# A change to a kernel

A Trainium2 kernel in raw Bass for eight cores. Each change is traced through the code before it is run; then its result is given, and at the end why.

## The inputs

From the reference program:

~~~python
kernel_name = 'mk_seq_preln_d1_jaxref_1024_8910de'
def setup_inputs(seed: int = 0):
    np.random.seed(seed)
    _w = jnp.asarray
    def _L0_attn_setup():
        import math
        import jax, jax.numpy as jnp
        import numpy as np
        N_HEADS = 16
        D_EMBED = 1024
        key = jax.random.key(seed)
        ks = jax.random.split(key, 5)
        b, l, d = (2, 2048, D_EMBED)
        return {'x': jax.random.normal(ks[0], (b, l, d), dtype=jnp.float32), 'w_in': jax.random.normal(ks[1], (3 * d, d), dtype=jnp.float32) * 0.02, 'b_in': jax.random.normal(ks[2], (3 * d,), dtype=jnp.float32) * 0.02, 'w_out': jax.random.normal(ks[3], (d, d), dtype=jnp.float32) * 0.02, 'b_out': jax.random.normal(ks[4], (d,), dtype=jnp.float32) * 0.02}
    _L0_attn_in = _L0_attn_setup()
    def _L0_ffn_setup():
        import jax, jax.numpy as jnp
        import numpy as np
        DIM = 1024
        def _reference_tuple_inner(x, W_r, W_k, W_v, mu_r, mu_k):
            B, T, C = x.shape
            x_prev = jnp.concatenate([jnp.zeros((B, 1, C), x.dtype), x[:, :-1, :]], axis=1)
            xr = mu_r * x + (1.0 - mu_r) * x_prev
            xk = mu_k * x + (1.0 - mu_k) * x_prev
            r = jax.nn.sigmoid(jnp.einsum('btc,dc->btd', xr, W_r))
            k = jnp.einsum('btc,dc->btd', xk, W_k)
            k_act = jnp.square(jax.nn.relu(k))
            out = r * jnp.einsum('btc,dc->btd', k_act, W_v)
            new_state = x[:, -1, :]
            return (out, new_state)
        key = jax.random.key(seed)
        ks = jax.random.split(key, 6)
        B, T, C = (8, 2048, DIM)
        x = jax.random.normal(ks[0], (B, T, C), dtype=jnp.float32)
        s = 1.0 / np.sqrt(C)
        W_r = jax.random.uniform(ks[1], (C, C), jnp.float32, -s, s)
        W_k = jax.random.uniform(ks[2], (C, C), jnp.float32, -s, s)
        W_v = jax.random.uniform(ks[3], (C, C), jnp.float32, -s, s)
        mu_r = jax.random.uniform(ks[4], (C,), jnp.float32)
        mu_k = jax.random.uniform(ks[5], (C,), jnp.float32)
        return {'x': x, 'W_r': W_r, 'W_k': W_k, 'W_v': W_v, 'mu_r': mu_r, 'mu_k': mu_k}
    _L0_ffn_in = _L0_ffn_setup()
    _d = {
        "L0_attn_x": _L0_attn_in["x"],
        "L0_attn_w_in": _L0_attn_in["w_in"],
        "L0_attn_b_in": _L0_attn_in["b_in"],
        "L0_attn_w_out": _L0_attn_in["w_out"],
        "L0_attn_b_out": _L0_attn_in["b_out"],
        "L0_ffn_W_r": _L0_ffn_in["W_r"],
        "L0_ffn_W_k": _L0_ffn_in["W_k"],
        "L0_ffn_W_v": _L0_ffn_in["W_v"],
        "L0_ffn_mu_r": _L0_ffn_in["mu_r"],
        "L0_ffn_mu_k": _L0_ffn_in["mu_k"],
    }
    _x0 = _d["L0_attn_x"]
    _d["L0_attn_x"] = jax.random.normal(jax.random.fold_in(jax.random.key(seed), 1), (16, 2048, 1024), dtype=_x0.dtype)
    del _x0
    return _d
~~~

## The kernel

This version passes the check below. Parts that the changes do not touch are left out, as marked.

~~~python
import numpy as np
import ml_dtypes
import concourse.bass as bass
import concourse.mybir as mybir
from concourse.bass_utils import run_bass_kernel_spmd
from contextlib import ExitStack
F32 = mybir.dt.float32
BF16 = mybir.dt.bfloat16
AF = mybir.ActivationFunctionType
OP = mybir.AluOpType
NH, DH, C, T = 16, 64, 1024, 2048
NCH = 8
NSEQ = 2
NWIN = 8
BIG = 3.0e38
EPS = 1e-5
RT_HALF = 0.7071067811865476
WIDX = {m: 2 * i for i, m in enumerate(("K", "Q", "V", "O", "F", "R", "G"))}
CAST_ORDER = (4, 5, 6, 7, 0, 8, 9, 10, 12, 11, 13, 2, 3, 1)
N_DIRECT = 4
HX, HR = 2, 3
HEAD = 12
def k_slot(s, c):
    return c if s == 0 else (8 + c if c < 4 else c - 4)
def pair_no(w, d, lt):
    return 32 * w + (4 * d + lt if w < 7 else 8 * lt + d)
def pair_of(p):
    w, i = p // 32, p % 32
    return (w, i // 4, i % 4) if w < 7 else (w, i % 8, i // 8)
def window_groups(w):
    at = {i: [] for i in range(64)}
    def put(i, *item):
        at[i].append(item)
    if w == 0:
        for d in range(7):
            for b in range(4):
                put(8 * d + b, "grp", "K", 0, d + 1, b)
            put(8 * d + 4, "grp", "Q", 0, d + 1, 0)
        for d in range(8):
            put(56 + d, "grp", "Q", 1, d, 0)
        for i in range(8):
            put(7 * i + 3, "cast", CAST_ORDER[i])
        for t in range(6):
            put(0, "xl", 16 + t)
        for t in range(16):
            put(3 * t + 2, "ln1", 16 + t)
            put(3 * t + 4, "norm", "ln1", 16 + t)
            if t + 6 < 16:
                put(3 * t + 4, "xl", 22 + t)
    if w > 0:
        post_groups(put, w - 1, 2 if w == 4 else 0)
        if w < 7 and w != 4:
            for d in range(8):
                put(54 + d, "grp", "Q", w + 1, d, 0)
        if w == 1:
            for i in range(5):
                put((14, 22, 30, 38, 44)[i], "cast", CAST_ORDER[8 + i])
            put(0, "hT", HR, 1, 1, w)
            put(8, "hT", 0, 1, 0, w)
            for c in range(4):
                put((8, 9, 18, 19)[c], "grp", "K", 1, c, 1)
                put(20 + c, "grp", "K", 1, c, 0)
            put(26, "hT", 0, 0, 2, w)
        elif w == 2:
            put(24, "cast", CAST_ORDER[13])
            put(0, "hT", HR, 1, 3, w)
            put(8, "hT", 1, 1, 2, w)
            for c in range(4):
                put((8, 9, 18, 19)[c], "grp", "K", 1, c, 3)
                put(20 + c, "grp", "K", 1, c, 2)
            put(26, "hT", 1, 0, 3, w)
        elif w == 3:
            put(8, "hT", 0, 1, 0, w)
        elif w == 4:
            put(0, "hT", HX, 1, 2, w)
            put(0, "hT", HR, 1, 3, w)
            put(8, "hT", 1, 1, 1, w)
            for i, (c, b) in zip((8, 9) + tuple(range(18, 32)),
                                 [(c, b) for b in (2, 3, 0, 1) for c in range(4, 8)]):
                put(i, "grp", "K", 1, c, b)
            for d in range(8):
                put(56 + d, "grp", "Q", 5, d, 0)
        elif w in (5, 6):
            put(8, "hT", (w - 1) % 2, 1, w - 3, w)
# ... lines 85 to 87 left out
    else:
        last_block(put)
    return at
def last_block(put):
    for half in range(2):
        for lt in range(4):
            put(18 + 4 * half + lt, "grp", "V", 7, half, lt)
    for lt in range(3):
        put((20, 36, 52)[lt], "alpha", 7, lt)
        put((36, 38, 53)[lt], "vmul", 7, lt)
    for lt in range(4):
        put((50, 51, 53, 54)[lt], "xload", 7, lt)
    for lt in range(3):
        for half in range(2):
            put(54 + 2 * lt + half, "grp", "O", 7, half, lt)
        put(57 + 2 * lt, "ln2", 7, lt)
        if lt < 2:
            put(59 + 2 * lt, "norm", "ln2", 7, lt)
    put(62, "mixk", 7, 0)
def last_stages(add):
    add(("norm", "ln2", 7, 2))
    add(("alpha", 7, 3))
    add(("vmul", 7, 3))
    add(("mixr", 7, 0))
    add(("mixk", 7, 2))
    add(("mixk", 7, 1))
    for half in range(2):
        add(("grp", "O", 7, half, 3))
    add(("grp", "R", 7, 0, 0))
    add(("ln2", 7, 3))
    add(("norm", "ln2", 7, 3))
    add(("mixr", 7, 1))
    add(("mixr", 7, 2))
    add(("mixk", 7, 3))
    add(("mixr", 7, 3))
    add(("grp", "R", 7, 1, 0))
    for part in range(2):
        for c in range(8):
            add(("grp", "F", 7, c, part))
    for lt in range(1, 4):
        for half in range(2):
            add(("grp", "R", 7, half, lt))
    for half in range(2):
        for lt in range(4):
            add(("grp", "G", 7, half, lt))
def post_groups(put, w, late):
    put(1, "alpha", w)
    for half in range(2):
        for lt in range(4):
            put(4 * half + lt, "grp", "V", w, half, lt)
    for lt in range(4):
        for half in range(2):
            put(10 + 2 * lt + half, "grp", "O", w, half, lt)
        put(12 + 2 * lt, "ln2", w, lt)
        put(14 + 2 * lt, "norm", "ln2", w, lt)
    turn = {0: 20, 1: 20, 3: 24}.get(w, 18)
    for lt in range(4):
        put(max(turn, 15 + 2 * lt), "mixk", w, lt)
    if w == 6:
        late = -1
    for lt in range(4):
        put(27 + late + 2 * lt, "mixr", w, lt)
    for c in range(8):
        put(30 + late + c, "grp", "F", w, c, 0)
    for half in range(2):
        for lt in range(4):
            r_at = 38 + lt if half == 0 else (46, 47, 49, 51)[lt]
            g_at = 42 + lt if half == 0 else (48, 50, 52, 53)[lt]
            put(r_at + late, "grp", "R", w, half, lt)
            put(g_at + late, "grp", "G", w, half, lt)
            put(g_at + late + (1 if w == 6 and half == 1 else 3), "store", w, half, lt)
def build_order():
    order = [("xl", n) for n in range(HEAD)]
    pend = []
    def add(item):
        if item[0] == "grp":
            while pend:
                order.append(("ev",) + pend.pop(0))
            order.append(item)
            pend.append(item[1:])
        else:
            order.append(item)
    for n in range(18):
        if n < 16:
            order.append(("ln1", n))
        if 1 <= n < 17:
            order.append(("norm", "ln1", n - 1))
            if n - 1 + HEAD < 16:
                order.append(("xl", n - 1 + HEAD))
        if n >= 2:
            order.append(("turn", n - 2))
            for at, g in ((5, ("K", 0, 0, 0)), (7, ("Q", 0, 0, 0)), (9, ("K", 0, 0, 1)),
                          (12, ("K", 0, 0, 2)), (15, ("K", 0, 0, 3))):
                if n - 2 == at:
                    add(("grp",) + g)
    for w in range(NWIN):
        at = window_groups(w)
        for i in range(64):
            p, mh = 32 * w + i // 2, i % 2
            order.append(("score", p, mh))
            while pend:
                order.append(("ev",) + pend.pop(0))
            order.append(("rowb", p, mh))
            if mh == 0 and p > 0:
                order.append(("exp", 2 * p - 1))
            if mh == 1:
                order.append(("exp", 2 * p))
            if w > 0 and not any(item[0] == "grp" for item in at[i]):
                order.append(("fill", p))
            for item in at[i]:
                add(item)
    while pend:
        order.append(("ev",) + pend.pop(0))
    order.append(("exp", 511))
    last_stages(add)
    while pend:
        order.append(("ev",) + pend.pop(0))
    return order
IN_ROWS = {("R", 1): 3, ("F", 0): 4, ("F", 1): 5, ("G", 0): 6}
def row_place(r):
    if r < 64:
        return r % 3
    return (3, 1, 2, 0)[r % 4] if r < 496 else (1, 2, 0)[(r - 496) % 3]
def row_of(loc):
    i = (3, row_place(509), row_place(510), row_place(511))[loc - 3]
    return i, max(r for r in range(512) if row_place(r) == i)
def group_weight(kind, a, b, c):
    if kind in ("K", "Q"):
        return WIDX[kind] + b // 4
    if kind == "F":
        return WIDX[kind] + b // 4
    return WIDX[kind] + b
def group_block(kind, a, b, c):
    if kind == "K":
        return (a, c)
    return (a // 4, a % 4)
def plan():
    order = build_order()
    gno, wslot, loads = {}, {}, []
    slots = [[None, -1], [None, -1], [None, -1]]
    hbuf = {(0, b): [b, 0] for b in range(4)}
# ... lines 229 to 231 left out
    mixwait = {}
    for item in order:
        if item[0] == "grp":
            g = len(gno)
            gno[item[1:]] = g
            q = group_weight(*item[1:])
            hit = [i for i in range(3) if slots[i][0] == q]
            if item[2] == 7 and (item[1], group_weight(*item[1:]) % 2) in IN_ROWS:
                i = IN_ROWS[item[1], group_weight(*item[1:]) % 2]
                if all(ld[1] != i for ld in loads):
                    loads.append((q, i, -1))
            elif hit:
                i = hit[0]
            else:
                i = min(range(3), key=lambda j: slots[j][1])
                loads.append((q, i, slots[i][1]))
                slots[i][0] = q
            if i < 3:
                slots[i][1] = g
            n_in_slot = sum(1 for ld in loads if ld[1] == i)
            wslot[item[1:]] = (i, n_in_slot)
            if item[1] in ("K", "Q", "V"):
# ... lines 254 to 272 left out
    by_group = {}
    at_row = {i: n for n, (q, i, g) in enumerate(loads) if i >= 3}
    for n, (q, i, g) in enumerate(loads):
        if g >= 0:
            by_group.setdefault(g, []).append(n)
    g = -1
    for item in order:
        out.append(item)
        if item == ("ln1", 9):
            out.append(("wload", 0))
        if item == ("ln1", 12):
            out.append(("wload", 1))
        if item == ("score", 2, 0):
# ... lines 286 to 288 left out
        if item == ("vmul", 7, 3):
            out.append(("wload", at_row[4]))
            out.append(("wload", at_row[5]))
        if item == ("norm", "ln2", 7, 3):
            out.append(("wload", at_row[6]))
            out.append(("wload", len(loads) - 1))
        if item[0] == "grp":
            g += 1
            for n in by_group.get(g, []):
                if n < len(loads) - 1:
                    out.append(("wload", n))
    return out, gno, wslot, loads, hwait, hready, mixwait
def build_program():
    nc = bass.Bass("TRN2", target_bir_lowering=False)
    x_in = nc.dram_tensor("x_in", [NSEQ, T, C], F32, kind="ExternalInput")
    wpk = nc.dram_tensor("wpk", [14, 128, 4096], F32, kind="ExternalInput")
    cols_in = nc.dram_tensor("cols_in", [128, 48], F32, kind="ExternalInput")
    ident_in = nc.dram_tensor("ident_in", [128, 128], BF16, kind="ExternalInput")
    out_tm = nc.dram_tensor("out_tm", [NSEQ, T, C], F32, kind="ExternalOutput")
    hscr = nc.dram_tensor("hscr", [NSEQ, T, C], BF16, kind="Internal")
    wscr = nc.dram_tensor("wscr", [14, 128, 4096], BF16, kind="Internal")
    bscr = nc.dram_tensor("bscr", [3, 2048], BF16, kind="Internal")
    ctx = ExitStack()
    A = ctx.enter_context
    def sb(name, cols, dt):
        return A(nc.sbuf_tensor(name, [128, cols], dt))
    kb = sb("kb", 12 * 2048, BF16)
    qb = sb("qb", 9 * 512, BF16)
    srow = sb("srow", 3 * 2048, F32)
    wbuf = sb("wbuf", 3 * 4096, BF16)
    hts = [sb("hT0", 4096, BF16), sb("hT1", 4096, BF16), sb("xkT", 4096, BF16), sb("xrT", 4096, BF16)]
    xkT, xrT = hts[HX], hts[HR]
# ... lines 321 to 328 left out
    opb = sb("opb", 4 * 512, BF16)
    ident = sb("ident", 128, BF16)
    bias3 = sb("bias3", 2048, BF16)
    ones3 = sb("ones3", 128, BF16)
# ... lines 333 to 338 left out
    rz = sb("rz", 64, F32)
    alpha = sb("alpha", 128, F32)
    nm = sb("nm", 8, F32)
    st = sb("st", 4 * 12, F32)
    mv = sb("mv", 4 * 2, F32)
    rs_t = sb("rs_t", 4 * 4, F32)
    half_neg = sb("half_neg", 1, F32)
    sg = [A(nc.psum_tensor("sg%d" % i, [128, 1024], F32)) for i in range(3)]
    pacc = [A(nc.psum_tensor("pacc%d" % i, [128, 512], F32)) for i in range(2)]
    order, gno, wslot, loads, hwait, hready, mixwait = plan()
    def sem(name):
        return A(nc.semaphore(name))
    s_const = sem("cols_loaded")
    s_bpart = sem("bias_part")
    s_bst = sem("bias_stored")
    s_bias = sem("bias_loaded")
    s_w0 = [sem("w_first%d" % i) for i in range(2)]
    s_turn = sem("tile_turned")
    s_tv = sem("turned_out_dve")
    s_ta = sem("turned_out_act")
    s_d7 = sem("last_diff_made")
    s_m7 = sem("last_scaled_made")
# ... lines 361 to 375 left out
    BF = [sem("bank_free0"), sem("bank_free1")]
# ... lines 377 to 394 left out
    s_fin = sem("sum_made")
    s_ini = sem("init_made")
    block = A(nc.Block())
    def ev(g):
        return BF[g % 2], g // 2 + 1
    norm_no, tr_cnt, st_cnt = {}, {}, {}
    ntr, nst = [0] * 4, [0] * 8
    hb_free, tr_of, st_of = {}, {}, {}
    for item in order:
        if item[0] in ("ln1", "ln2"):
            n = len(norm_no)
            norm_no[item] = n
            hb_free[n] = ntr[n % 4]
            if item[0] == "ln2":
                ntr[n % 4] += 1
                tr_of[n] = ntr[n % 4]
            if item[0] == "ln1" and item[1] >= 8:
                nst[n % 8] += 1
                st_of[n] = nst[n % 8]
    x_cnt, xs_n = {}, [0] * 6
    for item in order:
        if item[0] == "xl":
            if item[1] < 16:
                x_cnt[item] = (item[1] % HEAD, item[1] // HEAD + 1)
# ... lines 419 to 422 left out
        elif item[0] == "xload":
            xs_n[2 + item[2]] += 1
            x_cnt[item] = (2 + item[2], xs_n[2 + item[2]])
    n_direct = [sum(1 for ld in loads[:N_DIRECT] if ld[1] == i) for i in range(7)]
    def ln1_x(n):
        i, cnt = x_cnt[("xl", n)]
        return (head_x[i], s_head[i], 16 * cnt) if n < 16 else (xs[i][:, :], s_x[i], 16 * cnt)
    def row_buf(i):
        return x_ln[:, :] if i == 3 else srow[:, i * 2048:(i + 1) * 2048]
    def w_place(loc):
        return wbuf[:, loc * 4096:(loc + 1) * 4096] if loc < 3 else row_buf(row_of(loc)[0]).bitcast(BF16)
    def w_cols(label, m):
        o = (label[2] % 4) * 1024 + m * 128
        return w_place(wslot[label][0])[:, o:o + 128]
    def w_rows(label, m):
        return w_place(wslot[label][0])[:, m * 512:(m + 1) * 512]
    def s_full(r):
        return row_buf(row_place(r))
    def s_rows(r, mh):
        return s_full(r)[:, mh * 1024:(mh + 1) * 1024]
    row_free, last_row = {}, {}
    for r in range(512):
        row_free[r] = last_row.get(row_place(r), -1)
        last_row[row_place(r)] = r
    def turned(n):
        return sg[n % 3][:, 0:512].bitcast(BF16)
    def hb_tile(n):
        if 8 <= n < 32:
            return kb[:, 16384 + (n % 8) * 1024:16384 + (n % 8 + 1) * 1024]
        return hb[:, (n % 4) * 1024:(n % 4 + 1) * 1024]
    def tb(i):
        return tmp[:, i * 512:(i + 1) * 512]
    def tr(w, k):
        return tb(k % 4) if w < 6 else tb((k + 2) % 4)
    def h2(hf, lt, shift):
        o = 16 + lt * 128 + shift
        return h2T.rearrange("p (m c) -> p m c", m=8)[:, 4 * hf:4 * hf + 4, o:o + 128]
    def tile3(t, hf, lt):
        return t.rearrange("p (m c) -> p m c", m=8)[:, 4 * hf:4 * hf + 4, lt * 128:(lt + 1) * 128]
    def v7(k):
        return kb[:, 4 * 2048 + k * 1024:4 * 2048 + (k + 1) * 1024].bitcast(F32)
    def last_t(hf):
        return v7(3 + 4 * hf).rearrange("p (m c) -> p m c", m=4)
    def opt_of(w):
        return optT if w < 7 else hts[0]
    def f_cols(w, part):
        return (0, 512) if w < 7 else ((0, 384) if part == 0 else (384, 512))
    def tmix(w, hf):
        t = opb[:, hf * 1024:(hf + 1) * 1024].bitcast(F32) if w < 6 else tb(2 + hf)
        return t.rearrange("p (m c) -> p m c", m=4)
    def ob(w, k):
        return tb(k % 4) if w < 6 else tb(k % 2)
    def mu3(o, hf):
        return cols[:, o + 4 * hf:o + 4 * hf + 4].unsqueeze(2).to_broadcast([128, 4, 128])
    def fvt(i):
        return fv[:, i * 512:(i + 1) * 512]
    @block.tensor
    def _(e):
        done = 0
        for item in order:
            kind = item[0]
            if kind == "fill":
                w, d, lt = pair_of(item[1])
                e.wait_ge(*ev(done - 2))
                for m in range(6):
                    e.matmul(pacc[done % 2][:, :], ident[:, :], kb[:, k_slot(w // 4, d) * 2048:k_slot(w // 4, d) * 2048 + 512],
                             start=True, stop=True)
            elif kind == "score":
                _, p, mh = item
                w, d, lt = pair_of(p)
                if lt == 0:
                    need = [gno[("K", w // 4, d, 2 * mh)], gno[("K", w // 4, d, 2 * mh + 1)], gno[("Q", w, d, 0)]]
                    for g in need:
                        e.wait_ge(*ev(g))
                n = 2 * p + mh
                if n > 0:
                    e.wait_ge(s_row, 2 * n - 1)
                qo = ((8 * w + d) % 9) * 512 + lt * 128
                ko = k_slot(w // 4, d) * 2048 + mh * 1024
                for h in range(2):
                    for ab in range(2):
                        r0 = ab * 64
                        mm = e.matmul(sg[(2 * n + ab) % 3][:, h * 512:(h + 1) * 512],
                                      qb[r0:r0 + 64, qo:qo + 128],
                                      kb[r0:r0 + 64, ko + h * 512:ko + (h + 1) * 512],
                                      start=True, stop=True, tile_position=(r0, 0))
                        if h == 1:
                            mm.then_inc(s_sc, 1)
            elif kind == "turn":
                n = item[1]
                if n == 0:
                    e.wait_ge(s_const, 32)
                e.wait_ge(s_norm, n + 1)
                if n >= 3:
                    k = n - 3
                    e.wait_ge(s_ta if k % 2 else s_tv, k // 2 + 1)
                for m in range(8):
                    mm = e.transpose(turned(n)[:, m * 128:(m + 1) * 128],
                                     hb_tile(n)[:, m * 128:(m + 1) * 128], ident[:, :])
                mm.then_inc(s_turn, 1)
            elif kind == "grp":
                label = item[1:]
                what, a, b, c = label
                g = gno[label]
                done = g + 1
                i, n = wslot[label]
                if g < 5:
                    e.wait_ge(s_w0[i], 16)
                elif n <= n_direct[i]:
                    e.wait_ge(s_wd[i], 16 * n)
                else:
                    e.wait_ge(s_w[i], 16 * (n - n_direct[i]))
                if what in ("K", "Q", "V"):
                    buf, nh = hready[label]
                    if nh == 0:
                        e.wait_ge(s_tv, 2 * buf + 2)
                        e.wait_ge(s_ta, 2 * buf + 2)
                    else:
                        e.wait_ge(s_hT[buf], 16 * nh)
# ... lines 542 to 555 left out
                if g >= 2:
                    e.wait_ge(*ev(g - 2))
                f0, f1 = f_cols(a, c) if what == "F" else (0, 512)
                po = pacc[g % 2][:, 0:f1 - f0]
                if what in ("V", "O"):
                    if g == gno[("V", 0, 0, 0)]:
                        e.wait_ge(s_bias, 16)
                        e.wait_ge(s_ini, 3)
                    bc = (0 if what == "V" else 1024) + b * 512
                    e.matmul(po, ones3[0:3, :], bias3[0:3, bc:bc + 512], start=True, stop=False)
                for m in range(8):
                    if what in ("K", "Q"):
# ... lines 568 to 576 left out
    def _(e):
        for item in order:
            kind = item[0]
            if kind in ("score", "rowb"):
                _, p, mh = item
                n = 2 * p + mh
                for ab in ((0,) if kind == "score" else (1,)):
                    r = 2 * p + ab
                    e.wait_ge(s_sc, 2 * n + ab + 1)
                    col = nm[:, (r % 4) * 2 + mh:(r % 4) * 2 + mh + 1]
                    src = sg[(2 * n + ab) % 3][:, :]
                    if mh == 0:
                        if row_free[r] >= 0:
                            e.wait_ge(s_exp, row_free[r] + 1)
# ... lines 591 to 594 left out
                    else:
                        e.wait_ge(s_row, 4 * p + ab + 1)
                        e.tensor_scalar(s_rows(r, 1), src, 1.0, nm[:, (r % 4) * 2:(r % 4) * 2 + 1],
                                        op0=OP.mult, op1=OP.min, accum_out=col).then_inc(s_row, 1)
            elif kind in ("ln1", "ln2"):
                n = norm_no[item]
                j = n % 4
                if kind == "ln1":
                    src, sem_x, cnt = ln1_x(item[1])
                    e.wait_ge(sem_x, cnt)
                else:
# ... lines 606 to 608 left out
                    else:
                        e.wait_ge(*ev(gno[("O", w, 0, lt)]))
                        e.wait_ge(*ev(gno[("O", w, 1, lt)]))
                    src = xr_[lt]
                if n >= 4:
# ... lines 614 to 617 left out
                e.bn_aggr(mv[:, 2 * j:2 * j + 2], st[:, j * 12:(j + 1) * 12]).then_inc(s_mv, 1)
            elif kind == "turn" and item[1] % 2 == 0:
                n = item[1]
                e.wait_ge(s_turn, n + 1)
                e.tensor_copy(hts[n // 4].rearrange("p (m c) -> p m c", m=8)[:, :, (n % 4) * 128:(n % 4 + 1) * 128],
                              turned(n).rearrange("p (m c) -> p m c", m=8)).then_inc(s_tv, 1)
            elif kind == "mixk" and item[1] == 7 and item[2] >= 2:
                _, w, lt = item
# ... lines 626 to 651 left out
            elif kind == "vmul" and item[2] == 3:
                e.wait_ge(s_al, 22)
                for half in range(2):
                    e.wait_ge(*ev(gno[("V", 7, half, 3)]))
                    if half == 0:
                        for j in range(4):
                            e.wait_ge(s_opt[j], 32 * 8 if j < 3 else 32 * 7)
                    al = alpha[:, 64 + 48 + 8 * half:64 + 48 + 8 * half + 8]
                    t3 = v7(4 * half + 3).rearrange("p (h d) -> p h d", h=8)
                    o3 = opb[:, (2 + half) * 512:(3 + half) * 512].rearrange("p (h d) -> p h d", h=8)
                    e.tensor_tensor(o3, t3, al.unsqueeze(2).to_broadcast([128, 8, 64]), op=OP.mult).then_inc(s_vp7, 1)
            elif kind == "alpha" and item[1] == 7:
                lt = item[2]
                e.wait_ge(s_exp, 448 + 16 * (lt + 1))
# ... lines 666 to 669 left out
                e.wait_ge(s_al, 14 + 2 * lt + 1)
                e.tensor_tensor(alpha[:, zo:zo + 16], zb[:, zo:zo + 16], rz[:, 16 * lt:16 * lt + 16],
                                op=OP.mult).then_inc(s_al, 1)
            elif kind == "alpha":
                w = item[1]
                e.wait_ge(s_exp, 64 * (w + 1))
                if w >= 2:
                    e.wait_ge(s_vp, 8 * (w - 1))
                z = zb[:, (w % 2) * 64:(w % 2) * 64 + 64]
                e.reciprocal(rz[:, :], z).then_inc(s_al, 1)
                e.wait_ge(s_al, 2 * w + 1)
                e.tensor_tensor(alpha[:, (w % 2) * 64:(w % 2) * 64 + 64], z, rz[:, :],
                                op=OP.mult).then_inc(s_al, 1)
            elif kind == "ev":
                label = item[1:]
                what, a, b, c = label
                g = gno[label]
                if what == "O" and a == 7 and c == 3:
                    e.wait_ge(s_x[x_cnt[("xload", a, c)][0]], 16 * x_cnt[("xload", a, c)][1])
                    e.wait_ge(s_grp, g + 1)
                    xh = xr_[c][:, b * 512:(b + 1) * 512]
                    e.tensor_tensor(xh, pacc[g % 2][:, :], xh, op=OP.add).then_inc(BF[g % 2], 1)
                elif what == "G" and a == 7:
                    k = 4 * b + c
                    e.wait_ge(*ev(gno[("R", a, b, c)]))
                    e.wait_ge(s_grp, g + 1)
                    e.scalar_tensor_tensor(v7(k), v7(k), 1.0, pacc[g % 2][:, :],
                                           op0=OP.add, op1=OP.mult).then_inc(BF[g % 2], 1)
                    e.wait_ge(*ev(g))
                    xh = xr_[c][:, b * 512:(b + 1) * 512]
                    e.tensor_tensor(xh, v7(k), xh, op=OP.add).then_inc(s_fin7, 1)
    @block.scalar
    def _(e):
        e.wait_ge(s_const, 32)
        e.wait_ge(s_ini, 2)
        for item in order:
            kind = item[0]
            if kind == "exp":
                r = item[1]
                p, ab = r // 2, r % 2
                w, d, lt = pair_of(p)
                e.wait_ge(s_row, 4 * p + 3 + ab)
                zc = (w % 2) * 64 + lt * 16 + 2 * d + ab
                e.activation(s_full(r), s_full(r), AF.Exp,
                             bias=nm[:, (r % 4) * 2 + 1:(r % 4) * 2 + 2], scale=-1.0,
                             accum_out=zb[:, zc:zc + 1]).then_inc(s_exp, 1)
            elif kind == "turn" and item[1] % 2 == 1:
                n = item[1]
                e.wait_ge(s_turn, n + 1)
                e.activation(hts[n // 4].rearrange("p (m c) -> p m c", m=8)[:, :, (n % 4) * 128:(n % 4 + 1) * 128],
                             turned(n).rearrange("p (m c) -> p m c", m=8), AF.Copy).then_inc(s_ta, 1)
            elif kind == "norm":
                n = norm_no[item[1:]]
                j = n % 4
                src = ln1_x(item[2])[0] if item[1] == "ln1" else xr_[item[3]]
                if 4 <= n < 8:
                    e.wait_ge(s_turn, n - 3)
                elif 16 <= n < 24:
                    e.wait_ge(s_turn, n - 7)
                    e.wait_ge(s_hst[n % 8], 16 * st_of[n - 8])
                elif 24 <= n < 32:
                    e.wait_ge(s_hst[n % 8], 16 * st_of[n - 8])
                elif n >= 36:
                    e.wait_ge(s_tr[j], 16 * hb_free[n])
                e.wait_ge(s_rstd, 3 * n + 3)
                e.activation(hb_tile(n), src[:, :], AF.Identity,
                             bias=rs_t[:, 4 * j + 2:4 * j + 3], scale=rs_t[:, 4 * j + 1:4 * j + 2]).then_inc(s_norm, 1)
            elif kind == "ev":
                label = item[1:]
                what, a, b, c = label
                g = gno[label]
                if what == "K":
# ... lines 742 to 747 left out
                    o = k_slot(a, b) * 2048 + c * 512
                    e.activation(kb[:, o:o + 512], pacc[g % 2][:, :], AF.Identity,
                                 bias=cols[:, b:b + 1]).then_inc(BF[g % 2], 1)
                elif what == "Q":
# ... lines 752 to 754 left out
                    e.wait_ge(s_grp, g + 1)
                    e.activation(qb[:, (n % 9) * 512:(n % 9 + 1) * 512], pacc[g % 2][:, :], AF.Identity,
                                 bias=bq8[:, b:b + 1], scale=-0.125).then_inc(BF[g % 2], 1)
                elif what == "V":
# ... lines 759 to 765 left out
                    e.wait_ge(s_grp, g + 1)
                    e.activation(tb(k % 4) if a < 7 else v7(k), pacc[g % 2][:, :], AF.Copy).then_inc(BF[g % 2], 1)
                elif what == "O" and (a < 7 or c < 3):
                    k = 2 * c + b
# ... lines 770 to 777 left out
                    e.wait_ge(s_grp, g + 1)
                    e.activation(ob(a, k), pacc[g % 2][:, :], AF.Copy).then_inc(BF[g % 2], 1)
                elif what == "F":
                    k = 8 * c + b
                    if k < 4 and a < 6:
                        e.wait_ge(s_oa, 8 * a + k + 5)
                    elif k < 2:
                        e.wait_ge(s_oa, 8 * (a + 1) if a < 7 else 62)
                    else:
                        e.wait_ge(s_ka, 8 * a + k - (3 if a < 6 else 1))
                    e.wait_ge(s_grp, g + 1)
                    f0, f1 = f_cols(a, c)
                    e.activation(ob(a, k)[:, 0:f1 - f0], pacc[g % 2][:, 0:f1 - f0], AF.Relu,
                                 scale=RT_HALF).then_inc(BF[g % 2], 1)
                elif what == "G" and a < 7:
                    n = 8 * a + 4 * b + c
                    if n >= 2:
                        e.wait_ge(s_gu, n - 1)
                    e.wait_ge(s_grp, g + 1)
                    e.activation(fvt(n % 2), pacc[g % 2][:, :], AF.Copy).then_inc(BF[g % 2], 1)
                elif what == "R":
                    k = 4 * b + c
                    if a == 7 and c < 3:
                        e.wait_ge(s_vp, 62)
                    elif a == 7:
                        e.wait_ge(s_xr7, 4)
                    elif k >= 4:
                        e.wait_ge(s_fin, 8 * a + k - 3)
                    elif a < 6:
                        e.wait_ge(s_ka, 8 * a + k + 5)
                    else:
                        if k < 2:
                            e.wait_ge(s_xr, 8 * (a + 1))
                        e.wait_ge(s_ka, 8 * (a + 1))
                    e.wait_ge(s_grp, g + 1)
                    e.activation(tr(a, k) if a < 7 else v7(k), pacc[g % 2][:, :], AF.Tanh, scale=0.5).then_inc(BF[g % 2], 1)
    @block.gpsimd
    def _(e):
        for n in range(2):
            q, i, g = loads[n]
            e.dma_start(wbuf[:, i * 4096:i * 4096 + 1024], wpk[q, :, 0:1024]).then_inc(s_w0[i], 16)
        e.memset(half_neg[:, :], -0.5).then_inc(s_ini, 1)
        e.memset(bass.AP(h2T, 15, [[8 * 528, 128], [528, 8]]), 0.0).then_inc(s_prev, 1)
        e.wait_ge(s_const, 32)
        e.tensor_scalar(bq8[:, :], cols[:, 8:16], -0.125, None, op0=OP.mult).then_inc(s_ini, 1)
        for item in order:
            kind = item[0]
            if item == ("xl", 22):
                e.memset(ones3[:, :], 1.0).then_inc(s_ini, 1)
                rest = cols[:, 32:48]
                for i in range(3):
                    part = bpart[:, 16 * i:16 * (i + 1)]
                    e.tensor_copy(part, rest).then_inc(s_bpart, 1)
                    e.wait_ge(s_bpart, 2 * i + 1)
                    if i < 2:
                        left = brest[:, 16 * i:16 * (i + 1)]
                        e.tensor_tensor(left, rest, part, op=OP.subtract).then_inc(s_bpart, 1)
                        e.wait_ge(s_bpart, 2 * i + 2)
                        rest = left
            if kind == "wload" and item[1] < 2:
                q, i, g = loads[item[1]]
                e.dma_start(wbuf[:, i * 4096 + 1024:(i + 1) * 4096], wpk[q, :, 1024:4096]).then_inc(s_wd[i], 16)
            elif kind == "wload" and item[1] < N_DIRECT:
                q, i, g = loads[item[1]]
                if g >= 0:
                    e.wait_ge(s_grp, g + 1)
                e.dma_start(wbuf[:, i * 4096:(i + 1) * 4096], wpk[q, :, :]).then_inc(s_wd[i], 16)
            elif kind == "cast":
                q = item[1]
                e.dma_start(wscr[q, :, :], wpk[q, :, :]).then_inc(s_cast[q], 16)
            elif kind in ("ln1", "ln2"):
                n = norm_no[item]
                j = n % 4
                if n == 0:
                    e.wait_ge(s_ini, 2)
                if n >= 4:
                    e.wait_ge(s_norm, n - 3)
                e.wait_ge(s_mv, n + 1)
                e.tensor_scalar(rs_t[:, 4 * j:4 * j + 1], mv[:, 2 * j + 1:2 * j + 2], float(EPS), None,
                                op0=OP.add).then_inc(s_rstd, 1)
                e.wait_ge(s_rstd, 3 * n + 1)
                e.tensor_tensor(rs_t[:, 4 * j + 1:4 * j + 2], rs_t[:, 4 * j:4 * j + 1], half_neg[:, :],
                                op=OP.pow).then_inc(s_rstd, 1)
                e.wait_ge(s_rstd, 3 * n + 2)
                e.tensor_scalar(rs_t[:, 4 * j + 2:4 * j + 3], mv[:, 2 * j:2 * j + 1], rs_t[:, 4 * j + 1:4 * j + 2], -1.0,
                                op0=OP.mult, op1=OP.mult).then_inc(s_rstd, 1)
            elif kind == "vmul" and item[2] < 3:
                _, w, lt = item
                e.wait_ge(s_al, 14 + 2 * lt + 2)
                for half in range(2):
                    k, n = 4 * half + lt, 56 + 2 * lt + half
                    e.wait_ge(*ev(gno[("V", 7, half, lt)]))
                    if lt < 2:
                        e.wait_ge(s_opt[n % 4], 32 * 7)
                    else:
                        e.wait_ge(s_opt[0], 32 * 7 + 16 * (half + 1))
                    al = alpha[:, 64 + 16 * lt + 8 * half:64 + 16 * lt + 8 * half + 8]
                    t3 = v7(k).rearrange("p (h d) -> p h d", h=8)
                    o3 = opb[:, (n % 4) * 512:(n % 4 + 1) * 512].rearrange("p (h d) -> p h d", h=8)
# ... lines 877 to 909 left out
            elif kind == "mixr" and (item[1] < 7 or item[2] < 2):
# ... lines 911 to 923 left out
                if lt == 3:
# ... lines 925 to 928 left out
                    else:
                        e.tensor_copy(first, bass.AP(h2T, 527, [[8 * 528, 128], [528, 8]])).then_inc(s_prev, 1)
            elif kind == "ev":
                label = item[1:]
                what, a, b, c = label
                g = gno[label]
                if what == "V" and a < 7:
                    k = 4 * b + c
                    if k == 0:
                        e.wait_ge(s_al, 2 * a + 2)
                        if a > 0:
                            e.wait_ge(s_xr, 8 * a)
                    e.wait_ge(*ev(g))
                    n = 8 * a + k
                    if n >= 4:
                        pn = n - 4
                        e.wait_ge(s_opt[pn % 4], 16 * (2 * (pn // 8) + (pn % 8) // 4 + 1))
                    al = alpha[:, (a % 2) * 64 + c * 16 + 8 * b:(a % 2) * 64 + c * 16 + 8 * b + 8]
                    t3 = tb(k % 4).rearrange("p (h d) -> p h d", h=8)
                    o3 = opb[:, (n % 4) * 512:(n % 4 + 1) * 512].rearrange("p (h d) -> p h d", h=8)
                    e.tensor_tensor(o3, t3, al.unsqueeze(2).to_broadcast([128, 8, 64]),
                                    op=OP.mult).then_inc(s_vp, 1)
                elif what == "O" and (a < 7 or c < 3):
                    if b == 0:
                        e.wait_ge(s_x[x_cnt[("xload", a, c)][0]], 16 * x_cnt[("xload", a, c)][1])
                    e.wait_ge(*ev(g))
                    xh = xr_[c][:, b * 512:(b + 1) * 512]
                    e.tensor_tensor(xh, ob(a, 2 * c + b), xh, op=OP.add).then_inc(s_oa, 1)
                elif what == "F":
                    e.wait_ge(*ev(g))
                    if b == 0 and c == 0:
                        e.wait_ge(s_grp, gno[("O", a, 1, 3) if a < 7 else ("G", 6, 1, 3)] + 1)
# ... lines 961 to 963 left out
                elif what == "G" and a < 7:
                    k = 4 * b + c
                    e.wait_ge(*ev(gno[("R", a, b, c)]))
                    e.wait_ge(*ev(g))
                    xh = xr_[c][:, b * 512:(b + 1) * 512]
                    n = 8 * a + k
# ... lines 970 to 975 left out
    def _(e):
        e.dma_start(cols[:, :], cols_in[:, :]).then_inc(s_const, 16)
        e.dma_start(ident[:, :], ident_in[:, :]).then_inc(s_const, 16)
        for item in order:
            kind = item[0]
            if kind == "xl":
                n = item[1]
                i, cnt = x_cnt[item]
# ... lines 984 to 1002 left out
            elif kind == "wload" and item[1] >= N_DIRECT:
                q, i, g = loads[item[1]]
                e.wait_ge(s_cast[q], 16)
                if i >= 3:
# ... lines 1007 to 1009 left out
                e.dma_start(w_place(i), wscr[q, :, :]).then_inc(s_w[i], 16)
            elif kind == "norm" and item[1] == "ln1":
                n = item[2]
                s, t = n // 16, n % 16
# ... lines 1014 to 1018 left out
            elif kind == "hT":
                _, buf, s, b, _w = item
                g, cnt = hwait[item]
                for j in range(4):
                    n = norm_no[("ln1", 16 * s + 4 * b + j)]
                    e.wait_ge(s_hst[n % 8], 16 * st_of[n])
                e.wait_ge(s_grp, g + 1)
                e.dma_start_transpose(hts[buf].rearrange("p (m c) -> p m c", m=8)[:, :, :],
                                      hscr[s, b * 512:(b + 1) * 512, :]).then_inc(s_hT[buf], 16)
            elif kind == "norm":
                _, _l, w, lt = item
                n = norm_no[item[1:]]
# ... lines 1031 to 1081 left out
def _halves(MT):
    return [MT[:, h * 512:(h + 1) * 512].reshape(8, 128, 512).transpose(1, 0, 2).reshape(128, 4096)
            for h in range(2)]
# ... lines 1085 to 1093 left out
    wpk = np.empty((14, 128, 4096), np.float32)
# ... lines 1095 to 1106 left out
    return dict(wpk=wpk, cols_in=cols, ident_in=np.eye(128, dtype=ml_dtypes.bfloat16))
def kernel(**inputs):
    x = np.asarray(inputs["L0_attn_x"], np.float32)
    shared = _host_prep(inputs)
    nc = build_program()
    in_maps = []
    for core in range(8):
        m = dict(shared)
        m["x_in"] = np.ascontiguousarray(x[core * NSEQ:(core + 1) * NSEQ])
        in_maps.append(m)
    res = run_bass_kernel_spmd(nc, in_maps, core_ids=list(range(8)))
    return np.concatenate([r["out_tm"] for r in res.results], axis=0).astype(np.float32)
# ... lines 1119 to 1122 left out
~~~

## The check

Each version is built for the chip and then run in the instruction-level simulator with its race detector on. The run must end, and the outputs must be finite and agree with the reference within bounds. A version can fail by a data race, a semaphore race, a deadlock, NaN or inf, wrong values, a read of memory that it has not written, or a refusal by the build. The simulator fills memory that was never written with NaN and refuses most reads of bytes that still belong to an earlier tile.

## Change 1, to the kernel above

~~~diff
--- before.py
+++ after.py
@@ -40,7 +40,7 @@
             put(56 + d, "grp", "Q", 1, d, 0)
         for i in range(8):
             put(7 * i + 3, "cast", CAST_ORDER[i])
-        for t in range(6):
+        for t in range(2, 6):
             put(0, "xl", 16 + t)
         for t in range(16):
             put(3 * t + 2, "ln1", 16 + t)
@@ -167,24 +167,31 @@
             pend.append(item[1:])
         else:
             order.append(item)
-    for n in range(18):
+    for n in range(19):
         if n < 16:
             order.append(("ln1", n))
         if 1 <= n < 17:
             order.append(("norm", "ln1", n - 1))
             if n - 1 + HEAD < 16:
                 order.append(("xl", n - 1 + HEAD))
-        if n >= 2:
-            order.append(("turn", n - 2))
+            if n - 1 in (7, 8):
+                order.append(("xl", n + 8))
+        if n >= 3:
+            if n == 3:
+                order.append(("warm", 12))
+            order.append(("turn", n - 3))
+            order.append(("warm", 6))
             for at, g in ((5, ("K", 0, 0, 0)), (7, ("Q", 0, 0, 0)), (9, ("K", 0, 0, 1)),
-                          (12, ("K", 0, 0, 2)), (15, ("K", 0, 0, 3))):
-                if n - 2 == at:
+                          (12, ("K", 0, 0, 2))):
+                if n - 3 == at:
                     add(("grp",) + g)
     for w in range(NWIN):
         at = window_groups(w)
         for i in range(64):
             p, mh = 32 * w + i // 2, i % 2
             order.append(("score", p, mh))
+            if p == 0 and mh == 0:
+                add(("grp", "K", 0, 0, 3))
             while pend:
                 order.append(("ev",) + pend.pop(0))
             order.append(("rowb", p, mh))
@@ -487,6 +494,13 @@
                 for m in range(6):
                     e.matmul(pacc[done % 2][:, :], ident[:, :], kb[:, k_slot(w // 4, d) * 2048:k_slot(w // 4, d) * 2048 + 512],
                              start=True, stop=True)
+            elif kind == "warm":
+                if done == 0:
+                    e.wait_ge(s_const, 32)
+                elif done >= 2:
+                    e.wait_ge(*ev(done - 2))
+                for m in range(item[1]):
+                    e.matmul(pacc[done % 2][:, 0:128], ident[:, :], ident[:, :], start=True, stop=True)
             elif kind == "score":
                 _, p, mh = item
                 w, d, lt = pair_of(p)
@@ -700,6 +714,8 @@
                     e.tensor_tensor(xh, v7(k), xh, op=OP.add).then_inc(s_fin7, 1)
     @block.scalar
     def _(e):
+        e.wait_ge(s_ini, 1)
+        e.activation(alpha[:, 0:1], half_neg[:, :], AF.Identity)
         e.wait_ge(s_const, 32)
         e.wait_ge(s_ini, 2)
         for item in order:
@@ -813,9 +829,6 @@
                     e.activation(tr(a, k) if a < 7 else v7(k), pacc[g % 2][:, :], AF.Tanh, scale=0.5).then_inc(BF[g % 2], 1)
     @block.gpsimd
     def _(e):
-        for n in range(2):
-            q, i, g = loads[n]
-            e.dma_start(wbuf[:, i * 4096:i * 4096 + 1024], wpk[q, :, 0:1024]).then_inc(s_w0[i], 16)
         e.memset(half_neg[:, :], -0.5).then_inc(s_ini, 1)
         e.memset(bass.AP(h2T, 15, [[8 * 528, 128], [528, 8]]), 0.0).then_inc(s_prev, 1)
         e.wait_ge(s_const, 32)
@@ -834,6 +847,9 @@
                         e.tensor_tensor(left, rest, part, op=OP.subtract).then_inc(s_bpart, 1)
                         e.wait_ge(s_bpart, 2 * i + 2)
                         rest = left
+            if item in (("norm", "ln1", 0), ("norm", "ln1", 2)):
+                q, i, g = loads[item[2] // 2]
+                e.dma_start(wbuf[:, i * 4096:i * 4096 + 1024], wpk[q, :, 0:1024]).then_inc(s_w0[i], 16)
             if kind == "wload" and item[1] < 2:
                 q, i, g = loads[item[1]]
                 e.dma_start(wbuf[:, i * 4096 + 1024:(i + 1) * 4096], wpk[q, :, 1024:4096]).then_inc(s_wd[i], 16)
~~~

### Trace

1. The diff, hunk by hunk.
- `window_groups(0)`: `("xl", 16)` and `("xl", 17)` leave window 0.
- `build_order` head: the loop has 19 trips, and `xl` 16 and 17 follow norms 7 and 8. Turns come one trip later (`n - 3`). `("warm", k)` items are added. K(0,0,3) leaves the loop and comes after `("score", 0, 0)`.
- PE: a `warm` branch writes `pacc[done % 2][:, 0:128]` from `ident`.
- ACT: a first `activation` reads `half_neg`, writes `alpha[:, 0:1]`, and sits behind `s_ini` 1.
- Pool: the two `s_w0` loads move from the stream's start to the items norm 0 and norm 2.

2. Moved `xl` items. On trip n=8, n-1=7 adds `xl` 16; on n=9, `xl` 17. The relative order 16, 17, 18.. is kept. The slot counting for `xl` >= 16, the waits of the SP queue for it, and the placement of `xs` and `head_x` are left out. Whether `xs[0]` or `xs[1]` shares bytes with a head tile still in use cannot be read here, so this stays open and carries no weight.

3. Later turns against the norms. Do the `hb` buffers still recycle without a cycle? On trip n, ACT takes norm n-1 and then, if odd, the copy of turn n-3. Norm 4 (trip 5) waits `s_turn` >= 1, which is turn 0 from trip 3. Norm 7 (trip 8) waits `s_turn` >= 4, which is turn 3 from trip 6. Turn k waits `s_norm` >= k+1, from trip k+1, two trips before its own. Turn 15 (trip 18) waits for norm 15 (trip 16) and for turn 12's copy, `s_tv` >= 7, from trip 15. Norm 23 waits `s_turn` >= 16, and sixteen turns are made. No cycle appears.

4. `warm` and the accumulators. Group numbers are K000=0, Q000=1, K001=2, K002=3, K003=4. At `done` = 0 the branch waits `s_const` 32, so `ident` is present. At `done` = 1 it uses `pacc[1]`, which no group has written yet. At `done` = 4 it uses `pacc[0]`, last filled by g=2, after `ev(2)`, meaning `BF[0]` >= 2. That eviction has ended. The next group on that bank is g=`done`, on the same engine, and the Trainium skill's PSUM page states that matmuls complete in program order. The product is 128 columns, inside one bank. Closed by `e.wait_ge(*ev(done - 2))`.

5. The added ACT instruction. `half_neg` is written by Pool's first memset, which makes `s_ini` 1, and the wait precedes the read. The operand is `[128,1]` fp32 in SBUF and legal. `alpha[:, 0:1]` is next written by DVE at window 0's alpha, after `s_exp` 64; those exps are behind this activation on ACT, a strict FIFO queue. No value is taken from the early write.

6. Weight loads. `norm 0` maps to `loads[0]` and `norm 2` to `loads[1]`. Groups with g < 5 wait `s_w0[i]` 16, and K003 is still g=4, so the branch covers it. K(0,0,*) and Q(0,0,0) with b=0 use columns 0:1024 of the slot, exactly what these loads fill. Pool reaches them after `ln1` 0 and `ln1` 2, whose waits depend on DVE and ACT, not on weights. Nothing circular is found.

7. K003 moved behind the first score. Does `("score", 0, 0)` need it? With lt=0 and mh=0, `need` holds K000, K001 and Q(0,0,0), so the data is there. For mh=1 it needs K002 and K003. The evictions `ev K002` and `ev K003` come on ACT after score (0,0), and PE issues K003 before score (0,1). The values are available without a cycle.

8. What else did K003's place give? Its branch for `nh == 0`, with buf 3 for the fourth block, waits `s_tv` >= 8 and `s_ta` >= 8. In the old order these stood on PE ahead of the first score, and they are the only printed waits there that cover the final copies of the turns. The question is whether anything now keeps score (0,0) off PSUM that the turns still occupy.

9. Addresses. `turned(n)` is `sg[n % 3][:, 0:512]`, the first 2 KiB bank of the tensor. Turn 13 sits in `sg[1]`, turn 14 in `sg[2]`, turn 15 in `sg[0]`. Score n=0 writes `sg[(2 * n + ab) % 3]`: `sg[0]` for ab=0 and `sg[1]` for ab=1, with h=0 on columns 0:512. These are the same bytes as turns 15 and 13, both copied out by ACT because they are odd.

10. PE's waits between turn 15 and that write:
- turn 15: `s_norm` 16, and `s_tv` 7 for turn 12;
- `warm` 6 with `done` = 4: `BF[0]` >= 2;
- score (0,0): `ev(0)`, `ev(2)` and `ev(1)`; `if n > 0` skips `s_row`.

Could one of these imply the copy of turn 15? `ev K001` is flushed when K002 is added, after turn 12, so it precedes the copies of turns 13 and 15 on ACT. `s_norm` 16 comes from norm 15 on trip 16, and turn 13's copy follows it on the same trip. `s_tv` 7 is DVE's turn 12. None lies behind `s_ta` 7 or `s_ta` 8. The score branch is printed whole, so no unseen wait stands there.

11. Timing of the same stretch. ACT waits `s_turn` 16, which only turn 15's last transpose raises, and then reads 1024 bf16 elements per partition from `sg[0]`. PE runs six 128-column matmuls and then the score into the same bank. The six cost a few hundred nanoseconds at most by the issue gaps the Trainium skill gives in TensorE: Matmul & The Clock Gate, while an ACT pass over 1024 elements takes about 0.83 ns each plus its fixed part. The write therefore falls inside the read. The Trainium skill's PSUM — Partial Sum Buffer page says that a TensorE write and a ScalarE access to one bank and quadrant at once is a collision, which the hardware does not arbitrate. Even with lucky timing, no semaphore orders the two.

12. The second score. (0,1) writes `sg[2]` and `sg[0]` after K003, so turn 14's copy is covered by K003's `s_tv` 8. Only the first score is exposed.

13. Weighing. The surviving fault is the unordered pair of ACT's copy of turn 15 (with turn 13 beside it) and PE's score (0,0) on `sg[0]` and `sg[1]`. It exists on every schedule and comes before any output. Damaged hT values would be a later consequence. A hidden alias of `xs` would be of the same class. The forecast is a data race on PSUM.

Verdict before the run: it fails with a data race (chance of passing: 4 in 100).

### Result

The version failed with a data race.

~~~text
PsumBankConflict: PSUM bank conflict (core 0): PE WRITE(sg1) and the earlier Activation READ(sg1) both use PSUM bank 2, partitions 0-31, and nothing orders them: the earlier instruction is Activation instruction #27 and engine PE is only synchronized with Activation instructions through #26.
Prior Instruction I-12694 : ACT Activation out=[dt.bfloat16@xrT_set+128:[[4096, 128], [512, 8], [1, 128]]] in=[dt.bfloat16@sg1_set:[[2048, 128], [1, 1024]], 0, 1, 0] func=ActivationFunctionType.Copy  update:S[turned_out_act]++1
Current Instruction I-377 :  PE Matmult out=[dt.float32@sg1_set:[[1024, 128], [1, 512]]] in=[dt.bfloat16@kb_set+1572864:[[24576, 64], [1, 512]], dt.bfloat16@qb_set+294912:[[4608, 64], [1, 128]]] start_tensor_calc=True stop_tensor_calc=True tile_size=(64, 128) tile_position=(64, 0) 
~~~

## Trying a fix

Steps 9 and 10 found it: ACT #27 is turn 13's copy out of `sg1` (update `turned_out_act`, destination `xrT`+128), and the PE Matmult at tile_position (64, 0) is score (0,0) with ab=1. PE must wait for ACT's copies; `s_ta` 8 covers turns 13 and 15.

~~~diff
--- before.py
+++ after.py
@@ -510,4 +510,6 @@
                         e.wait_ge(*ev(g))
                 n = 2 * p + mh
+                if n == 0:
+                    e.wait_ge(s_ta, 8)
                 if n > 0:
                     e.wait_ge(s_row, 2 * n - 1)
~~~

The eight odd turns raise `s_ta` to exactly 8, so the first score follows the reads of `sg[1]` and `sg[0]`. Turn 14's `sg[2]` stays covered by K003 before score (0,1). ACT's copies need only transposes issued earlier, so no cycle appears. The wait also restores the order after norm 15. The main remaining risk is the earlier `xl` 16 and 17, whose buffers and waits are left out. Chance of passing: 86 in 100.

The patched version passed the check.

The run confirms that one wait on `s_ta` clears the check; the patched version was not run on a chip. The patch cures the fault: the first score now follows ACT's copies of turns 13 and 15, and K(0,0,3) keeps its new place. The forecast's "restores the order after norm 15" is false: turn 15's `s_norm` 16 already gave PE that order. The pass settles the `xl` risk for the simulator.

## Why change 1 failed

A write to a PSUM bank and quadrant must be ordered after the earlier readers of that bank and quadrant on other engines, by a wait of its own or by an earlier wait that implies it. Formerly K(0,0,3) stood before the first score, and its waits `2 * buf + 2` on `s_tv` and `s_ta` protected it; `if n > 0` gives that score none.

A chip would likely be harmed, chiefly through turn 15 (not run): the hardware neither arbitrates nor stalls such a collision, as the page cited in step 11 says.

The trace in hindsight. The forecast before the run of change 1 was right. Step 10 decided it, and it holds.

Step 11 claims more than it shows in "The write therefore falls inside the read": issue gaps and an estimate make that likely and do not prove it, and the message names turn 13's read, an earlier one, while turn 15's overlap was not run.

Step 6 is false in "whose waits depend on DVE and ACT": for n < 4 Pool skips `s_norm`, leaving `s_mv` and its own counts, and norms 0 and 2 follow `ln1` 1 and 3.

Step 8's `nh == 0` rests in part on left-out lines of `plan`. Step 2's doubt over `xs` is settled for the simulator by the patched version, which keeps that order.

To carry over. When a group is moved behind an instruction that reuses PSUM, list the waits the group carried and check that some wait still orders every earlier reader of those banks before the new write, especially where a first-trip guard such as `if n > 0` skips one.
